# A change to a kernel

A Trainium2 kernel in raw Bass. Each change is traced through the code before it is run; then its result is given, and at the end why.

## The inputs

From the reference program:

~~~python
kernel_name = 'mk_recurrent_d1_jaxref_r4_9cc255'
~~~

The reference program's inputs, by name, type and shape:

~~~text
L0_attn_u: float32 [8, 1024, 256]
L0_attn_D: float32 [256]
L0_attn_Lambda_re: float32 [64]
L0_attn_Lambda_im: float32 [64]
L0_attn_log_dt: float32 [256]
L0_attn_W_re: float32 [256, 64]
L0_attn_W_im: float32 [256, 64]
L0_ffn_w_gate: float32 [704, 256]
L0_ffn_w_up: float32 [704, 256]
L0_ffn_w_down: float32 [256, 704]
~~~

## The kernel

This version passes the check below. Parts that the changes do not touch are left out, as marked.

~~~python
from contextlib import ExitStack
import numpy as np
import concourse.bass as bass
from concourse import mybir
F32 = mybir.dt.float32
F16 = mybir.dt.float16
BF16 = mybir.dt.bfloat16
U32 = mybir.dt.uint32
I32 = mybir.dt.int32
ALU = mybir.AluOpType
ACT = mybir.ActivationFunctionType
AX_X = mybir.AxisListType.X
AX_XY = mybir.AxisListType.XY
P = 128
SEQS, LSEQ, H = 8, 1024, 256
NT = SEQS * LSEQ // P
NP = NT // 2
BPS = LSEQ // P
TAPS = 128
NS = 64
I = 704
BLK = 16
NB = I // BLK
XB = H // BLK
KT = H // P
NC = 2 * (NB + XB)
RT = (I + P - 1) // P
NC11 = 2 * I // P
JO, JI = 8, 2
FH, FA = 4, 8
C2 = 2
NQ = H // C2
G8 = 8
EPS = 1e-5
TINY = 1e-12
SHRINK = 1.0 + 2.0 ** -22
XS = 2.0 ** 11
CS = 2.0 ** 8
MAGIC = 1.5 * 2.0 ** 23
SQ = 0.15625 * 2.0 ** 22
C0 = 1.375 * 2.0 ** 22
EXPONENT = 0x7F800000
EXP1 = 2.0 ** 23
PARTS = ((0, NQ // 2), (NQ // 2, NQ // 4 * 3), (NQ // 4 * 3, NQ))
class Steps:
    def __init__(self, eng, sem):
        self.eng, self.sem, self.n = eng, sem, 0
    def mark(self, ins):
        ins.then_inc(self.sem, 1)
        self.n = self.n + 1
        return ins
    def settle(self, upto=None):
        self.eng.wait_ge(self.sem, self.n if upto is None else upto)
def after(eng, sem, value):
    if not isinstance(value, int) or value > 0:
        eng.wait_ge(sem, value)
def build(nc, u, u_rev, D, Lre, Lim, logdt, Wre, Wim, wg, wu, wd, out):
    kpad = nc.dram_tensor("kpad", (H, 2, 3 * P), F16)
# ... lines 59 to 61 left out
    with ExitStack() as ctx:
        ctx.enter_context(nc.allow_non_contiguous_dma(reason="a small load of D"))
        def sb(name, shape, dt):
            return ctx.enter_context(nc.sbuf_tensor(name, shape, dt))
        def sem(name):
            return ctx.enter_context(nc.semaphore(name))
# ... lines 68 to 79 left out
        def carve(words):
            used[0] += words
            assert used[0] <= 14336
            return work[:, used[0] - words:used[0]]
# ... lines 84 to 88 left out
        LATE = used[0]
# ... lines 90 to 94 left out
        xhl = [xhl_words[:, 2 * H * i:2 * H * (i + 1)].bitcast(F16).rearrange("p (t c) -> p t c", t=2) for i in range(2)]
        xT_words = carve(4 * H)
        xT = [xT_words[:, 2 * H * i:2 * H * (i + 1)].bitcast(F16).rearrange("p (t c k) -> p t c k", t=2, c=4) for i in range(2)]
# ... lines 98 to 101 left out
        def small(words):
            su[0] += words
            assert su[0] <= 864
            return sm[:, su[0] - words:su[0]]
        HB, XH = slice(0, 2 * NB), slice(2 * NB, NC)
# ... lines 107 to 113 left out
        ps = ctx.enter_context(nc.psum_tensor("ps", [P, 4096], F32))
# ... lines 115 to 124 left out
        def by_two(tiles):
            return tiles.rearrange("p t (q c) -> p t q c", c=C2)
        def x_part(part, g):
            return xh[:, :, part, bass.ds(g * 4, 4), :].rearrange("p q t c -> p t q c")
# ... lines 129 to 149 left out
        k_free = sem("k_free")
        k_pad = sem("k_pad")
        k_zero = sem("k_zero")
        k_split = sem("k_split")
        k_dram = sem("k_dram")
        w_blk = sem("w_blk")
        k_max = sem("k_max")
# ... lines 157 to 170 left out
        w_tr = sem("w_tr")
        w_ca = sem("w_ca")
        con_ok = sem("con_ok")
        v_ok = sem("v_ok")
        q_ok = sem("q_ok")
        rn_ok = sem("rn_ok")
        nm_ok = sem("nm_ok")
        fl_ok = sem("fl_ok")
        ln_ok = sem("ln_ok")
        fl_in = sem("fl_in")
        k_am = sem("k_am")
        k_sc = sem("k_sc")
        a_xs = sem("a_xs")
        a_hi = sem("a_hi")
        a_lp = sem("a_lp")
        x_in = [sem(f"x_in{i}") for i in range(2)]
        x_n = sem("x_n")
        x_r = sem("x_r")
        x_hl = sem("x_hl")
        x_tp = sem("x_tp")
        x_tc = sem("x_tc")
        t_in = [sem(f"t_in{i}") for i in range(2)]
        cv_h = sem("cv_h")
        cv_e = sem("cv_e")
        gu_p = sem("gu_p")
        sg_a = sem("sg_a")
        h_v = sem("h_v")
        v_v = sem("v_v")
        sq_a = sem("sq_a")
        p2_v = sem("p2_v")
        gs_a = sem("gs_a")
        b6_v = sem("b6_v")
        tb_p = sem("tb_p")
        hl_v = sem("hl_v")
        hT_p = sem("hT_p")
        hT_a = sem("hT_a")
        dn_p = sem("dn_p")
        g_a = sem("g_a")
        o_in = sem("o_in")
        f_p = sem("f_p")
# ... lines 211 to 215 left out
        RW = RT * H
        WW = 2 * RW + 2 * I
        scr, late = [0], [LATE - 1024]
        def scratch(words):
            scr[0] += words
            assert scr[0] <= LATE - 1024
            return work[:, scr[0] - words:scr[0]]
        def lasting(words):
            late[0] += words
            assert late[0] <= LATE
            return work[:, late[0] - words:late[0]]
# ... lines 227 to 263 left out
        W_MATS = ((0, nbk), (nbk, 2 * nbk), (2 * nbk, WW // BLK))
        W_COLS = (slice(0, RW), slice(RW, 2 * RW), slice(2 * RW, WW))
# ... lines 266 to 272 left out
        def by_block(words, b0, b1):
            sc = wrs[:, b0:b1].rearrange("p (b k) -> p b k", k=1).to_broadcast([P, b1 - b0, BLK])
            return words.rearrange("p (b k) -> p b k", k=BLK), sc
        def part_of(cols, out, part, width, scale):
            q = r_f16[:, cols, :].rearrange("p (t b) k -> p t (b k)", b=width // BLK)
            o = out[:, :, part * width:(part + 1) * width]
            sc = scale[:, cols, :].rearrange("p c (o i) -> p c o i", o=1)
            return q, o, sc.to_broadcast([P, cols.stop - cols.start, JO, JI])
        def columns(x, ch):
            return slice(0 if ch else 2 * NB, NC if x else 2 * NB)
        def pieces(x, ch):
            c = columns(x, ch)
            if not ch:
                return [c]
            middle = NC // 2 if x else NB
            return [slice(0, middle), slice(middle, c.stop)]
        def pieces_before(it):
            return 2 * it + 1 if not isinstance(it, int) or it > 0 else it + 2
        C_GATE, C_FLOOR, C_DOWN, C_CONV, C_ROUND = range(5)
        w_out = []
        for n in range(8):
            mat, part, k = n // 4, n // 2 % 2, n % 2
            b = 512 * (n if n < 5 else n - 5)
            w_out.append((ps[:, b:b + I // 2].bitcast(F16), wgu[:, part, k, mat * I:mat * I + I]))
        DOWN_BANK = [512 * b for b in (4, 5, 6, 4, 5)]
        for n in range(5):
            dst, c0, chunks = (wdh, 4 * n, NC11) if n < 3 else (wdl, 4 * (n - 3), RT)
            c = min(4, chunks - c0)
            w_out.append((ps[:, DOWN_BANK[n]:DOWN_BANK[n] + 128 * c].bitcast(F16).rearrange("p (c h) -> p c h", h=H),
                          dst[:, c0:c0 + c, :]))
        block = ctx.enter_context(nc.Block())
        NF = NT // 4
        S_CONV = NP // 4
        PAIRS = (H // G8) // 3
        S_TAIL = S_CONV + 2 * PAIRS
        def groups_before(it):
            return min((it - S_CONV) // 2 * 3 + (it - S_CONV) % 2 * 2, H // G8) if it > S_CONV else 0
        def groups_of(it):
            return groups_before(it + 1) - groups_before(it)
        PEEL = 4
        TURNS = (2, 3, 0, 1)
        FIRST = NT // 4 - 2
        OPEN = (19, 24)
        LAST = ((NT - 8, NT - 6), (NT - 6, NT - 4), (NT - 4, NT - 2), (NT - 2, NT - 1), (NT - 1, NT))
        CLOSING = {S_TAIL: ((12, 0), (12, 1), (0, 2), (1, 2), (2, 2), (3, 2)),
                   S_TAIL + 1: ((4, 2), (5, 2), (6, 2), (7, 2)),
                   S_TAIL + 2: ((8, 2), (9, 2), (10, 2), (11, 2), (13, 0)),
                   S_TAIL + 3: ((12, 2), (13, 1), (13, 2))}
        @block.sync
        def _(sp):
            def load_x(p, par):
                after(sp, x_r, p - 1)
                sp.dma_start(xin[1 - par], u_t[:, bass.ds(p * 2, 2), :]).then_inc(x_in[par], 16)
            sp.dma_start(dt, bass.AP(logdt.tensor, logdt.offset, [[0, P], [1, H]])).then_inc(s_small, 16)
            for m, w in enumerate((Lre, Lim)):
                dst = (lre, lim)[m]
                for half in range(2):
                    sp.dma_start(dst[64 * half:64 * half + 64, :], w.rearrange("(n o) -> n o", o=1)).then_inc(s_small, 16)
            for m, w in enumerate((Wre, Wim)):
                for half in range(2):
                    sp.dma_start(wn[:, m, :, 64 * half:64 * half + 64],
                                 w.rearrange("(t p) n -> p t n", p=P)).then_inc(s_wn, 16)
            sp.wait_ge(s_const, 2)
            sp.dma_start(dk[0:P:FA, :], D.rearrange("(o g) -> o g", g=16)).then_inc(s_d, 16)
            for m, w in enumerate((wg, wu)):
                base = wraw[:, m * RW:(m + 1) * RW].rearrange("p (t k) -> p t k", k=H)
                sp.dma_start(base[:, 0:RT - 1, :], w[0:(RT - 1) * P, :].rearrange("(t p) k -> p t k", p=P)).then_inc(s_w, 16)
                sp.dma_start(base[0:I - (RT - 1) * P, RT - 1, :], w[(RT - 1) * P:I, :]).then_inc(s_w, 16)
            sp.dma_start(wraw[:, 2 * RW:].rearrange("p (t i) -> p t i", t=2),
                         wd.rearrange("(t p) i -> p t i", p=P)).then_inc(s_w, 16)
            for i in range(4):
                sp.dma_start(gbuf[:, 16 * i:16 * i + 16, :], urev[:, 16 * i:16 * i + 16, :]).then_inc(s_xa[i], 16)
            for p in range(2):
                load_x(p, p)
            sp.wait_ge(k_zero, 1)
            for lo in (0, 2 * P - 1):
                w = P - 1 if lo == 0 else P
                sp.dma_start(kpad.ap()[:, :, lo:lo + w].rearrange("(p a) b i -> p (a b) i", p=P),
                             zero.bitcast(F16).rearrange("p (r i) -> p r i", i=P)[:, :, 0:w]).then_inc(k_pad, 16)
            load_x(2, 0)
            def store_filter():
                sp.wait_ge(k_split, 3)
                for part, src in enumerate((kh, kl)):
                    for a in range(8):
                        sp.dma_start(
                            bass.AP(kpad, part * 3 * P + P - 1 + 16 * a, [[16 * 6 * P, 16], [6 * P, 16], [1, 16]]),
                            src[a:P:FA, :].rearrange("p (g b) -> p g b", b=16)).then_inc(k_dram, 16)
            def load_t(n, par):
                after(sp, cv_h, n - 1)
                sp.dma_start(tpl[par], bass.AP(kpad, n * (4 * 6 * P), [[1, P], [3 * P, 8], [1, 2 * P]])
                             ).then_inc(t_in[par], 16)
            def copy_input(i):
                if i < SEQS - 1:
                    sp.dma_start(out[i:i + 1], u[i:i + 1]).then_inc(o_in, 16)
            for it in range(PEEL):
                load_x(it + 3, (it + 1) % 2)
                if it == 2:
                    store_filter()
                copy_input(it)
            for it in range(PEEL, S_CONV):
                load_x(it + 3, (it + 1) % 2)
                copy_input(it)
            sp.wait_ge(k_pad, 32)
            sp.wait_ge(k_dram, 16 * 16)
            sp.wait_ge(w_ca, 13)
            load_t(0, 0)
            sp.wait_ge(x_hl, 2 * S_CONV + 4)
            load_t(1, 1)
            with sp.Fori(0, PAIRS - 1) as q:
                for par in range(2):
                    load_x(q * 2 + (S_CONV + par + 3), 1 - par)
                    for k in range(4 - 2 * par):
                        load_t(q * 6 + (4 * par + k + 2), k % 2)
            for it in range(S_TAIL - 2, NP - 3):
                load_x(it + 3, (it + 1) % 2)
                for n in range(2 * groups_before(it) + 2, min(2 * groups_before(it + 1) + 2, H // 4)):
                    load_t(n, n % 2)
            for n in range(2 * groups_before(NP - 3) + 2, H // 4):
                load_t(n, n % 2)
            sp.wait_ge(cv_h, H // 4)
            sp.dma_start(u_last, u_t[:, NT - 8:NT, :]).then_inc(u_in, 16)
            for n, (t0, t1) in enumerate(LAST):
                sp.wait_ge(f_t, n + 1)
                sp.dma_start(out_t[:, t0:t1, :], gbuf[:, t0:t1, :]).then_inc(f_st, 16)
            sp.wait_ge(f_st, 16 * len(LAST))
        @block.gpsimd
        def _(pool):
            own = Steps(pool, pool_n)
            nc.gpsimd.memset(dk, 0.0).then_inc(s_const, 1)
            for t in (id16[:], id32):
                own.mark(nc.gpsimd.memset(t, 0.0))
                own.settle()
                own.mark(nc.gpsimd.affine_select(out=t, in_=t, compare_op=ALU.not_equal, fill=1.0, base=0,
                                                 pattern=[[-1, P]], channel_multiplier=1))
            own.mark(nc.gpsimd.memset(flip, 0.0))
            own.settle()
            own.mark(nc.gpsimd.affine_select(out=flip, in_=flip, compare_op=ALU.not_equal, fill=1.0, base=1 - P,
# ... lines 410 to 412 left out
            def tables(it, x, ch):
                cols = columns(x, ch)
                pool.wait_ge(b6_v, it + 1)
                after(pool, hl_v, it - 1)
                pool.wait_ge(x_hl, it * 2 + 4 if x else 2 * NP)
                if ch:
                    after(pool, p2_v, it - 1)
                    own.mark(nc.gpsimd.tensor_scalar(ei.bitcast(I32), mt.bitcast(I32), 1.0 / EXP1, None, ALU.mult))
                if x:
                    own.mark(nc.gpsimd.tensor_scalar(s_[:, XH], b6[:, XH], XS, None, ALU.mult))
                if ch:
                    own.settle()
# ... lines 425 to 435 left out
                if ch:
                    after(pool, gs_a, it - 1)
                    nc.gpsimd.tensor_scalar(p2.bitcast(I32), ei.bitcast(I32), EXP1, None, ALU.mult).then_inc(p2_v, 1)
            def a_low(g):
                pool.wait_ge(a_hi, g + 1)
                nc.gpsimd.tensor_tensor(x_part(1, g), by_two(gbuf[:, 4 * g:4 * g + 4, :]), x_part(0, g), ALU.subtract
                                        ).then_inc(a_lp, 1)
            def gated(n, part):
                q0, q1 = PARTS[part]
                pool.wait_ge(g_a, n * 4 + 4)
                pool.wait_ge(cv_e, q1 * C2 // G8)
                gc = by_two(gbuf[:, 4 * n:4 * n + 4, :])[:, :, q0:q1, :]
                yc = yv[:, q0:q1, 4 * n:4 * n + 4, :].rearrange("p q t c -> p t q c")
                nc.gpsimd.tensor_tensor(gc, gc, yc, ALU.mult).then_inc(f_p, 1)
            def add_out(t0, t1):
                nc.gpsimd.dma_start(out_t[:, t0:t1, :], gbuf[:, t0:t1, :], accum_op=ALU.add).then_inc(f_out, 16)
# ... lines 452 to 474 left out
            def some_gated(it):
                room = 4
                ready = [(n, part) for n, part in todo if 4 * n + 3 <= it * 2 - 5 and it >= OPEN[part]]
                for n, part in sorted(ready, key=lambda job: (job[1], job[0])):
                    room -= 2 if part == 0 else 1
                    if room < 0:
                        break
                    gated(n, part)
                    todo.remove((n, part))
                    made[0] += 1
            def closing_gated(it):
                assert not todo
                for n, part in CLOSING[it]:
                    gated(n, part)
                    made[0] += 1
                    if part == 2 and n % 2:
                        stores.append(n // 2 * 8)
            def some_stores():
                if stores:
                    pool.wait_ge(f_p, made[0])
                    if sent[0] == 0:
                        pool.wait_ge(o_in, 16 * (SEQS - 1))
                for t0 in stores:
                    add_out(t0, t0 + 8)
                    sent[0] += 1
                stores.clear()
            for it in range(NP + 1):
                tables(it, it < NP - 2, it >= 1)
                some_stores()
                if it < NP - 2:
                    pool.wait_ge(x_hl, 2 * (it + 3))
                elif it < NP:
                    pool.wait_ge(hl_v, it)
                if it < S_CONV:
                    a_low(it * 2)
                    a_low(it * 2 + 1)
                if OPEN[0] <= it < S_TAIL:
                    some_gated(it)
                elif S_TAIL <= it < NP:
                    closing_gated(it)
                    if it == NP - 1:
# ... lines 516 to 519 left out
        def _(act):
            def a_scale(g):
                for t in range(4):
                    tile = gbuf[:, bass.ds(g * 4 + t, 1), :].rearrange("p o h -> p (o h)")
                    ins = nc.scalar.activation(tile, tile, ACT.Identity, scale=rs_c[:, bass.ds(g * 4 + t, 1)],
                                               bias=nm_c[:, bass.ds(g * 4 + t, 1)])
                ins.then_inc(a_xs, 1)
            def a_high(g, count):
                act.wait_ge(a_xs, count)
                if isinstance(g, int) and g == 0:
                    act.wait_ge(k_max, 1)
                    act.wait_ge(w_ca, 13)
                nc.scalar.activation(x_part(0, g), by_two(gbuf[:, bass.ds(g * 4, 4), :]), ACT.Copy).then_inc(a_hi, 1)
            def x_norm(p, par):
                act.wait_ge(x_in[par], (p - par) * 8 + 16)
                for t in range(2):
                    tile = xin[1 - par][:, t, :]
                    ins = nc.scalar.activation(tile, tile, ACT.Identity, scale=rstd[:, bass.ds(p * 2 + t, 1)],
                                               bias=nmr[:, bass.ds(p * 2 + t, 1)])
                ins.then_inc(x_n, 1)
            def x_copy(p, par):
                act.wait_ge(x_tp, p + 1)
                after(act, gu_p, p * 2 - 2)
                nc.scalar.copy(xT[par], p_xT).then_inc(x_tc, 1)
            def h_copy(n, par, src=p_hT):
                act.wait_ge(hT_p, n + 1)
                after(act, dn_p, n - 1)
                nc.scalar.copy(hT[par], src).then_inc(hT_a, 1)
            def silu_gate(m):
                act.wait_ge(gu_p, m + 1)
                after(act, h_v, m)
                nc.scalar.activation(sg, p_gu[:, 0:I], ACT.Silu, scale=con[:, C_GATE:C_GATE + 1]).then_inc(sg_a, 1)
            def silu_out(n, t, par, src=None):
                act.wait_ge(dn_p, n + 1)
                nc.scalar.activation(gbuf[:, bass.ds(n, 1), :].rearrange("p o h -> p (o h)"),
                                     p_dn[:, t, :] if src is None else src, ACT.Silu,
                                     scale=gsc[par][:, t:t + 1]).then_inc(g_a, 1)
            def square(it, pp, x, ch, n):
                if n == 0:
                    after(act, hl_v, it - 1)
                    after(act, x_hl, it * 2 + 4 if x else 2 * NP)
                c = pieces(x, ch)[n]
                act.wait_ge(v_v, pieces_before(it) + (n + 1))
                nc.scalar.activation(d_bf[:, c], by_blk[pp][:, c], ACT.Square,
                                     scale=float(SQ ** 0.5)).then_inc(sq_a, 1)
            def down_scale(p, par):
                act.wait_ge(p2_v, p + 1)
                after(act, g_a, p * 2 - 2)
                nc.scalar.activation(gsc[par], p2, ACT.Copy, scale=con[:, C_DOWN:C_DOWN + 1]).then_inc(gs_a, 1)
            def y_copy(c8):
                act.wait_ge(cv_h, c8 * 2 + 2)
                nc.scalar.activation(yv[:, bass.ds(c8 * 4, 4), :, :].rearrange("p q t c -> p q c t"),
                                     p_cv.rearrange("p (q c) t -> p q c t", c=C2), ACT.Copy,
                                     scale=con[:, C_CONV:C_CONV + 1]).then_inc(cv_e, 1)
            def step(it, par, x, xt, xn, gu, ch, td, a2=False, cv=0, c0=None, td1=True, first=True, more=None):
                if td:
                    h_copy(it * 2 - 4, 0)
                if a2 and first:
                    a_scale(it * 2)
                if gu and first:
                    silu_gate(it * 2)
                square(it, 1 - par, x, ch, 0)
                if ch:
                    square(it, 1 - par, x, ch, 1)
                if td and td1:
                    if a2:
                        after(act, a_lp, it)
                    silu_out(it * 2 - 5, 1, 1 - par)
                if xt:
                    x_copy(it + 1, 1 - par)
                if cv:
                    y_copy(c0)
                if xn:
                    x_norm(it + 3, 1 - par)
                if a2:
                    scaled = it + 7 if isinstance(it, int) and it < 2 else it + (NT // 8 + 1)
                    if not first:
                        a_high(it * 2, scaled)
                if more is not None:
                    a_scale(more)
                if gu:
                    silu_gate(it * 2 + 1)
                if td:
                    h_copy(it * 2 - 3, 1)
                if a2:
                    if first:
                        a_high(it * 2, scaled)
                    a_high(it * 2 + 1, scaled)
                if td:
                    if a2:
                        act.wait_ge(a_lp, it)
                    silu_out(it * 2 - 4, 0, par)
                if ch:
                    down_scale(it - 1, 1 - par)
                if cv == 2:
                    y_copy(c0 + 1)
            act.wait_ge(s_small, 16 * 5)
            nc.scalar.activation(dt, dt, ACT.Exp).then_inc(k_exp, 1)
# ... lines 618 to 655 left out
            def weights_out(ns):
                for n in ns:
                    act.wait_ge(w_tr, n + 1)
                    src, dst = w_out[n]
                    nc.scalar.copy(dst, src).then_inc(w_ca, 1)
            def high(m):
                act.wait_ge(w_g, m + 1)
                nc.scalar.copy(gu_hi[m], wraw[:, W_COLS[m]]).then_inc(w_h, 1)
            high(0)
            act.wait_ge(k_pad, 32)
            x_norm(1, 1)
            a_scale(7)
            high(1)
            weights_out(range(0, 6))
            square(-2, 1, True, False, 0)
            weights_out(range(6, 8))
            a_scale(9)
            x_copy(0, 0)
            a_scale(11)
            act.wait_ge(w_g, 3)
            for k in range(2):
                nc.scalar.copy(dn_hi[k], dn_src).then_inc(w_h, 1)
            a_scale(0)
            square(-1, 0, True, False, 0)
            weights_out(range(8, 11))
            x_norm(2, 0)
            act.wait_ge(w_lo, 3)
            silu_gate(0)
            weights_out(range(11, 13))
            x_copy(1, 1)
            act.wait_ge(k_sc, 1)
            nc.scalar.activation(kt, kt, ACT.Copy, scale=mxs).then_inc(k_split, 1)
            act.wait_ge(k_split, 1)
            nc.scalar.copy(kh, kt).then_inc(k_split, 1)
            for it in range(PEEL):
                step(it, it % 2, True, it >= 1, True, True, it >= 1, it >= 2, a2=True, td1=it >= 3, first=it >= 1,
                     more=13 if it == 1 else None)
                if it == 1:
                    a_scale(15)
            with act.Fori(0, (S_CONV - PEEL) // 2) as q:
                for par in range(2):
                    step(q * 2 + (PEEL + par), par, True, True, True, True, True, True, a2=True)
            act.wait_ge(con_ok, 1)
            with act.Fori(0, PAIRS) as q:
                for par in range(2):
                    step(q * 2 + (S_CONV + par), par, True, True, True, True, True, True, cv=2 - par, c0=q * 3 + 2 * par)
            for it in range(S_TAIL, NP - 2):
                step(it, it % 2, True, True, it < NP - 3, True, True, True, cv=groups_of(it), c0=groups_before(it))
            step(NP - 2, 0, False, True, False, True, True, True)
            step(NP - 1, 1, False, False, False, True, True, True)
            h_copy(NT - 4, 0)
            silu_out(NT - 5, 1, 1)
            square(NP, 1, False, True, 0)
            h_copy(NT - 3, 1)
            square(NP, 1, False, True, 1)
            silu_out(NT - 4, 0, 0)
            silu_out(NT - 3, 1, 0, p_dn2)
            down_scale(NP - 1, 1)
            for t in range(2):
                h_copy(NT - 2 + t, t, (p_hT, p_hT2)[t])
            for t in range(2):
                silu_out(NT - 2 + t, t, 1, (None, p_dn2)[t])
        @block.vector
        def _(dve):
            own = Steps(dve, dve_n)
            V = nc.vector
            def scales(it, pp, x, ch):
                cols = columns(x, ch)
# ... lines 724 to 729 left out
                own.settle()
                floor = fl_p if ch else fl
                own.mark(V.scalar_tensor_tensor(s_[:, cols], bm[:, cols], SHRINK / 6.0, floor[:, cols], ALU.mult, ALU.max))
                own.settle()
                own.mark(V.reciprocal(rs[:, cols], s_[:, cols]))
            def scales_and_largest(it, pp, x, ch):
# ... lines 736 to 744 left out
                if ch:
                    own.mark(ins)
                    own.settle()
                    V.tensor_reduce(mt, b6[:, HB].rearrange("p (t b) -> p t b", t=2), AX_X, ALU.max).then_inc(b6_v, 1)
                else:
                    ins.then_inc(b6_v, 1)
                    dve.wait_ge(b6_v, it + 1)
                own.mark(V.reciprocal(rs_p[:, cols], b6[:, cols]))
            def inverse(pp, x, ch, rs=rs):
                own.settle()
                for c in pieces(x, ch):
                    v = by_blk[pp][:, c]
                    sc = rs[:, c].rearrange("p (c k) -> p c k", k=1).to_broadcast([P, c.stop - c.start, BLK])
                    V.tensor_tensor(v, v, sc, ALU.mult).then_inc(v_v, 1)
            def twice(cols):
                return s_[:, cols].rearrange("p (c i) -> p c i", i=1).to_broadcast([P, cols.stop - cols.start, JI])
            def scale_hi(cols):
                own.settle()
                own.mark(V.tensor_scalar(shi[:, cols, :], twice(cols), XS, None, ALU.mult))
                own.settle()
            def scale_lo(cols):
                own.mark(V.scalar_tensor_tensor(slo[:, cols, :], twice(cols), XS, shi[:, cols, :], ALU.mult, ALU.subtract))
            def round_a(it, pp, n, c):
                dve.wait_ge(sq_a, pieces_before(it) + (n + 1))
                v = by_blk[pp][:, c]
                own.mark(V.scalar_tensor_tensor(v, d_bf[:, c], C0, v, ALU.add, ALU.subtract))
            def round_b(pp, c, seen):
                own.settle(seen)
                return V.scalar_tensor_tensor(r_f16[:, c], d_bf[:, c], C0, by_blk[pp][:, c], ALU.add, ALU.subtract)
            def x_parts(p, par):
                dve.wait_ge(x_r, p + 1)
                after(dve, x_tp, p - 1)
                for part, scale in enumerate((shi, slo)):
                    q, o, sc = part_of(XH, xhl[par], part, H, scale)
                    V.tensor_tensor(o, q, sc, ALU.mult).then_inc(x_hl, 1)
            def x_first(p):
                scales(p - 2, 1 - p, True, False)
                inverse(1 - p, True, False)
            def x_second(p):
                scale_hi(XH)
                scale_lo(XH)
                round_a(p - 2, 1 - p, 0, XH)
                round_b(1 - p, XH, own.n).then_inc(x_r, 1)
                own.settle()
            def h_mult(m, t, par):
                dve.wait_ge(sg_a, m + 1)
                V.tensor_tensor(vb[par][:, I * t:I * t + I], sg, p_gu[:, I:2 * I], ALU.mult).then_inc(h_v, 1)
            def h_parts(p, par, only=(0, 1)):
                own.settle()
                after(dve, hT_p, p * 2 - 2)
                t0, t1 = only[0], only[-1] + 1
                for part, scale in enumerate((shi, slo)):
                    q, o, sc = part_of(slice(NB * t0, NB * t1), hilo[par][:, t0:t1], part, I, scale)
                    ins = V.tensor_tensor(o, q, sc, ALU.mult)
                    own.mark(ins) if part == 0 else ins.then_inc(hl_v, 1)
            own.mark(V.memset(fl[:, XH], TINY))
            own.mark(V.memset(fl[:, HB], 0.0))
# ... lines 802 to 840 left out
            for m, (a, b) in enumerate(W_MATS):
                ins = V.tensor_reduce(mxi[:, m:m + 1], wbm[:, a:b], AX_X, ALU.max)
                own.mark(ins) if m < 2 else ins.then_inc(w_max, 1)
            def statistics(i):
                dve.wait_ge(s_xa[i], 16)
                for t in range(NT // 4 * i, NT // 4 * (i + 1)):
                    own.mark(V.bn_stats(stt[:, t * 6:t * 6 + 6], gbuf[:, t, :]))
            def largest_of_rows(made, n, done):
                dve.wait_ge(made, 1)
                own.mark(V.tensor_reduce(mrow[0:n, 0:1], p_row[0:n, :], AX_X, ALU.max))
                own.settle()
                V.tensor_copy(row[0:n, :], mrow[0:n, 0:1].to_broadcast([n, P])).then_inc(done, 1)
# ... lines 853 to 860 left out
            own.settle()
            own.mark(V.tensor_scalar(mean, mean, 0.5, None, ALU.mult))
            own.mark(V.scalar_tensor_tensor(rq, rq, 0.25, rq, ALU.mult, ALU.mult))
            own.mark(V.tensor_scalar(va, va, 1.0 / H, EPS, ALU.mult, ALU.add))
            own.settle()
            V.tensor_tensor(va, va, rq, ALU.add).then_inc(v_ok, 1)
            def powers(cols):
                own.mark(V.tensor_scalar(mxo[:, cols], p_all[:, cols], 1e-30, None, ALU.max))
                own.settle()
                own.mark(V.tensor_scalar(mp2[:, cols].bitcast(U32), mxo[:, cols].bitcast(U32), EXPONENT, None,
                                         ALU.bitwise_and))
                own.settle()
                own.mark(V.reciprocal(minv[:, cols], mp2[:, cols]))
# ... lines 874 to 900 left out
            def round_matrix(m):
                v, d = wraw[:, W_COLS[m]], w_d16[m]
                dve.wait_ge(w_sq, m + 1)
                own.settle()
                own.mark(V.scalar_tensor_tensor(v, d, C0, v, ALU.add, ALU.subtract))
                own.settle()
                own.mark(V.scalar_tensor_tensor(v, d, C0, v, ALU.add, ALU.subtract))
                own.settle()
                q, sc = by_block(v, W_MATS[m][0], W_MATS[m][1])
                V.tensor_tensor(q, q, sc, ALU.mult).then_inc(w_g, 1)
            def low(m):
                lo, src, hi = ((gu_lo[0], wraw[:, W_COLS[0]], gu_hi[0]), (gu_lo[1], wraw[:, W_COLS[1]], gu_hi[1]),
                               (dn_lo, dn_src, dn_hi[0]))[m]
                dve.wait_ge(w_h, m + 1)
                V.tensor_tensor(lo, src, hi, ALU.subtract).then_inc(w_lo, 1)
# ... lines 916 to 944 left out
            own.settle()
            V.tensor_scalar(con[:, C_CONV:C_CONV + 1], mp2[:, 3:4], 1.0 / (XS * CS), None, ALU.mult).then_inc(con_ok, 1)
            V.tensor_scalar(mxs, minv[:, 3:4], XS, None, ALU.mult).then_inc(k_sc, 1)
            def step(it, par, x, gu, ch, first=True):
                pp = 1 - par
                cols, parted = columns(x, ch), pieces(x, ch)
                scales_and_largest(it, pp, x, ch)
                inverse(pp, x, ch, rs_p)
                if gu and first:
                    h_mult(it * 2, 0, par)
                for n, c in enumerate(parted):
                    round_a(it, pp, n, c)
                last = round_b(pp, cols, own.n)
                dve.wait_ge(tb_p, it + 1)
                if x:
                    last.then_inc(x_r, 1)
                else:
                    own.mark(last)
                if ch:
                    if x:
                        dve.wait_ge(x_r, it + 3)
                    h_parts(it - 1, pp)
                if x:
                    own.settle()
                    x_parts(it + 2, par)
                if gu:
                    h_mult(it * 2 + 1, 1, par)
            dve.wait_ge(fl_in, 2)
            for it in range(PEEL):
                start = own.n
                step(it, it % 2, True, True, it >= 1, it >= 1)
            per_step = own.n - start
            def loop(s0, s1):
                start = own.n
                with dve.Fori(0, (s1 - s0) // 2) as q:
                    for par in range(2):
                        own.n = q * (2 * per_step) + (start + par * per_step)
                        step(q * 2 + (s0 + par), par, True, True, True)
                own.n = start + per_step * (s1 - s0)
            loop(PEEL, NP - 2)
            step(NP - 2, 0, False, True, True)
            step(NP - 1, 1, False, True, True)
            def gate_y(t0, t1):
                dve.wait_ge(g_a, t1)
                gc = by_two(gbuf[:, t0:t1, :])
                return V.tensor_tensor(gc, gc, yv[:, :, t0:t1, :].rearrange("p q t c -> p t q c"), ALU.mult)
            def finish(n):
                t0, t1 = LAST[n]
                gate_y(t0, t1).then_inc(f_y, 1)
                dve.wait_ge(f_y, n + 1)
                V.tensor_tensor(gbuf[:, t0:t1, :], gbuf[:, t0:t1, :], u_last[:, t0 - (NT - 8):t1 - (NT - 8), :], ALU.add
                                ).then_inc(f_t, 1)
            scales_and_largest(NP, 1, False, True)
            inverse(1, False, True, rs_p)
            dve.wait_ge(cv_e, H // G8)
            dve.wait_ge(u_in, 16)
            for t, c in enumerate(pieces(False, True)):
                round_a(NP, 1, t, c)
                own.mark(round_b(1, c, own.n))
# ... lines 1004 to 1009 left out
        def _(pe):
            T = nc.tensor
# ... lines 1012 to 1032 left out
            def transposed_gate_up(n):
                mat, part, k = n // 4, n // 2 % 2, n % 2
                pe.wait_ge((w_h, w_lo)[part], mat + 1)
                src = (st_hi, st_lo)[part].rearrange("p (m t k c) -> p m t k c", m=2, t=RT, k=KT)
                dst = w_out[n][0]
                for t in range(RT):
                    w = min(P, I - t * P)
                    last = T.transpose(dst[:, t * P:t * P + w], src[0:w, mat, t, k, :], id16[0:w, 0:w])
                last.then_inc(w_tr, 1)
            def transposed_down(n):
                pe.wait_ge(*((w_h, 4) if n < 3 else (w_lo, 3)))
                src, c0, chunks = (sd_hi, 4 * n, NC11) if n < 3 else (sd_lo, 4 * (n - 3), RT)
                dst = ps[:, DOWN_BANK[n]:DOWN_BANK[n] + 512].bitcast(F16).rearrange("p (c h) -> p c h", h=H)
                for c in range(c0, min(c0 + 4, chunks)):
                    for t in range(2):
                        last = T.transpose(dst[:, c - c0, t * P:t * P + P], src[:, t, c * P:c * P + P], id16[:])
                last.then_inc(w_tr, 1)
            for n in range(0, 8):
                if n >= 5:
                    pe.wait_ge(w_ca, n - 4)
                transposed_gate_up(n)
            def x_transpose(p, par):
                pe.wait_ge(x_hl, p * 2 + 2)
                after(pe, x_tc, p)
                after(pe, hT_a, p * 2 - 5)
                for t in range(2):
                    for c in range(4):
                        last = T.transpose(p_xT[:, t, c, :], xhl[par][:, t, c * P:c * P + P], id16[:])
                last.then_inc(x_tp, 1)
            def gate_up(m, t, par, first):
                if first is not None:
                    pe.wait_ge(x_tc, first)
                after(pe, h_v, m)
                spans = [(0, 512), (512, 1024), (1024, 2 * I)]
                todo = [(0, 0), (0, 1), (1, 0), (1, 1), (2, 0), (3, 0)]
                for n, (c, part) in enumerate(todo):
                    for a, b in spans:
                        last = T.matmul(p_gu[:, a:b], xT[par][:, t, c, :], wgu[:, part, c % 2, a:b],
                                        start=(n == 0), stop=(n == len(todo) - 1))
                last.then_inc(gu_p, 1)
            def h_transpose(n, t, par, dst=p_hT, copied=None):
                after(pe, hT_a, n if dst is p_hT else n - 1)
                if copied is not None:
                    pe.wait_ge(x_tc, copied)
                for c in range(NC11):
                    last = T.transpose(dst[:, c, :], hilo[par][:, t, c * P:c * P + P], id16[:])
                last.then_inc(hT_p, 1)
            def down(n, t, dst=None):
                dst = p_dn[:, t, :] if dst is None else dst
                pe.wait_ge(hT_a, n + 1)
                if dst is not p_dn2:
                    after(pe, g_a, n)
                for c in range(NC11):
                    T.matmul(dst, hT[t][:, c, :], wdh[:, c, :], start=(c == 0), stop=False)
                for c in range(RT):
                    last = T.matmul(dst, hT[t][:, c, :], wdl[:, c, :], start=False, stop=(c == RT - 1))
                last.then_inc(dn_p, 1)
            def conv(c8, half):
                pe.wait_ge(t_in[half], c8 * 16 + 16)
                if half == 0:
                    after(pe, cv_e, c8)
                for c in range(4):
                    col = xh[:, (c8 * 4 + half * 2) + c // 2, :, :, c % 2]
                    dst = p_cv[:, 4 * half + c, :]
                    dst1 = dst.rearrange("p (s b) -> p s b", b=BPS)[:, :, 1:BPS]
                    for n, (tp, xp) in enumerate(((0, 0), (0, 1), (1, 0))):
                        T.matmul(dst, tpl[half][:, 2 * c + tp, 0:P], col[:, xp, :],
                                 start=(n == 0), stop=False)
                    for n, (tp, xp) in enumerate(((0, 0), (0, 1), (1, 0))):
                        before = col[:, xp, :].rearrange("p (s b) -> p s b", b=BPS)[:, :, 0:BPS - 1]
                        last = T.matmul(dst1, tpl[half][:, 2 * c + tp, P:2 * P], before, start=False, stop=(n == 2))
                last.then_inc(cv_h, 1)
            def keep_running(count):
                for n in range(count):
                    T.matmul(ps[:, 1024:1024 + H], id16[:], wdh[:, n % NC11, :], start=True, stop=True)
            def step(it, par, x, gu, td, cv=0):
                if td:
                    pe.wait_ge(hl_v, it - 1)
                    h_transpose(it * 2 - 4, 0, par, copied=min(it + 1, NP))
                if gu:
                    gate_up(it * 2, 0, par, it + 1)
                if x:
                    x_transpose(it + 1, 1 - par)
                if cv:
                    pe.wait_ge(a_lp, NT // 4)
                    conv(groups_before(it), 0)
                if td and it > 2:
                    down(it * 2 - 5, 1)
                if cv:
                    conv(groups_before(it), 1)
                if gu:
                    gate_up(it * 2 + 1, 1, par, None)
                if td:
                    h_transpose(it * 2 - 3, 1, par, copied=it + 2 if x else None)
                if cv == 2:
                    conv(groups_before(it) + 1, 0)
                if td:
                    down(it * 2 - 4, 0)
                if cv == 2:
                    conv(groups_before(it) + 1, 1)
            x_transpose(0, 0)
            pe.wait_ge(w_ca, 8)
            gate_up(0, 0, 0, 1)
            pe.wait_ge(w_pad, 1)
            transposed_down(0)
            pe.wait_ge(k_free, 1)
            transposed_down(1)
            pe.wait_ge(k_max, 1)
            T.transpose(p_row[0:1, :], mxi[:, 3:4], id32).then_inc(k_row1, 1)
            transposed_down(2)
            pe.wait_ge(k_one, 1)
            T.transpose(p_all[:, 3:4], row[0:1, :], id32[0:1, 0:1]).then_inc(k_all, 1)
            pe.wait_ge(w_ca, 9)
            transposed_down(3)
            pe.wait_ge(w_ca, 10)
            transposed_down(4)
            x_transpose(1, 1)
            gate_up(1, 1, 0, None)
            pe.wait_ge(w_ca, 13)
            for it in range(1, NP - 1):
                step(it, it % 2, True, True, it >= 2, groups_of(it) if it >= S_CONV else 0)
            step(NP - 1, 1, False, True, True)
            step(NP, 0, False, False, True)
            down(NT - 3, 1, p_dn2)
            pe.wait_ge(h_v, NT)
            for t in range(2):
                keep_running(6 + 2 * t)
                pe.wait_ge(hl_v, NP + t)
                h_transpose(NT - 2 + t, t, 1, (p_hT, p_hT2)[t])
            for t in range(2):
                if t == 1:
                    pe.wait_ge(g_a, NT - 2)
                down(NT - 2 + t, t, (None, p_dn2)[t])
_INS = ["L0_attn_u", "L0_attn_D", "L0_attn_Lambda_re", "L0_attn_Lambda_im", "L0_attn_log_dt", "L0_attn_W_re",
        "L0_attn_W_im", "L0_ffn_w_gate", "L0_ffn_w_up", "L0_ffn_w_down"]
def kernel(**inputs):
    import concourse.bacc as bacc
    from concourse.bass_utils import run_bass_kernel_spmd
    nc = bacc.Bacc("TRN2", target_bir_lowering=False, num_devices=1)
    arrays = {name: np.ascontiguousarray(inputs[name]) for name in _INS}
    u = _INS[0]
    rev = np.ascontiguousarray(arrays[u].reshape(NT, P, H)[:, ::-1])
    args = []
    for name in _INS:
        a = arrays[name]
        args.append(nc.dram_tensor(name, a.shape, mybir.dt.from_np(a.dtype), kind="ExternalInput").ap())
    arrays["u_rev"] = rev
    args.insert(1, nc.dram_tensor("u_rev", rev.shape, F32, kind="ExternalInput").ap())
    out = nc.dram_tensor("out", (SEQS, LSEQ, H), F32, kind="ExternalOutput").ap()
# ... lines 1182 to 1185 left out
~~~

## The check

Each version is built for the chip and then run in the instruction-level simulator with its race detector on. The run must end, and the outputs must be finite and agree with the reference within bounds. A version can fail by a data race, a semaphore race, a deadlock, NaN or inf, wrong values, a read of memory that it has not written, or a refusal by the build. The simulator fills memory that was never written with NaN and refuses most reads of bytes that still belong to an earlier tile.

## Change 1, to the kernel above

~~~diff
--- before.py
+++ after.py
@@ -189,6 +189,7 @@
         x_hl = sem("x_hl")
         x_tp = sem("x_tp")
         x_tc = sem("x_tc")
+        x_td = [sem(f"x_td{i}") for i in range(2)]
         t_in = [sem(f"t_in{i}") for i in range(2)]
         cv_h = sem("cv_h")
         cv_e = sem("cv_e")
@@ -364,31 +365,29 @@
             def copy_input(i):
                 if i < SEQS - 1:
                     sp.dma_start(out[i:i + 1], u[i:i + 1]).then_inc(o_in, 16)
-            for it in range(PEEL):
-                load_x(it + 3, (it + 1) % 2)
+            def x_transpose(p):
+                sp.wait_ge(x_hl, p * 2 + 2)
+                sp.wait_ge(gu_p, p * 2 - 2)
+                sp.dma_start_transpose(xT[p % 2].rearrange("p t c k -> p (t c) k"),
+                                       xhl[p % 2].rearrange("p t c -> p (t c)")).then_inc(x_td[p % 2], 16)
+            for it in range(NP - 2):
+                if it < NP - 3:
+                    load_x(it + 3, (it + 1) % 2)
+                x_transpose(it + 2)
                 if it == 2:
                     store_filter()
-                copy_input(it)
-            for it in range(PEEL, S_CONV):
-                load_x(it + 3, (it + 1) % 2)
-                copy_input(it)
-            sp.wait_ge(k_pad, 32)
-            sp.wait_ge(k_dram, 16 * 16)
-            sp.wait_ge(w_ca, 13)
-            load_t(0, 0)
-            sp.wait_ge(x_hl, 2 * S_CONV + 4)
-            load_t(1, 1)
-            with sp.Fori(0, PAIRS - 1) as q:
-                for par in range(2):
-                    load_x(q * 2 + (S_CONV + par + 3), 1 - par)
-                    for k in range(4 - 2 * par):
-                        load_t(q * 6 + (4 * par + k + 2), k % 2)
-            for it in range(S_TAIL - 2, NP - 3):
-                load_x(it + 3, (it + 1) % 2)
-                for n in range(2 * groups_before(it) + 2, min(2 * groups_before(it + 1) + 2, H // 4)):
-                    load_t(n, n % 2)
-            for n in range(2 * groups_before(NP - 3) + 2, H // 4):
-                load_t(n, n % 2)
+                if it < S_CONV:
+                    copy_input(it)
+                if it == S_CONV - 1:
+                    sp.wait_ge(k_pad, 32)
+                    sp.wait_ge(k_dram, 16 * 16)
+                    sp.wait_ge(w_ca, 13)
+                    load_t(0, 0)
+                if it == S_CONV:
+                    load_t(1, 1)
+                if it >= S_CONV:
+                    for n in range(2 * groups_before(it) + 2, min(2 * groups_before(it + 1) + 2, H // 4)):
+                        load_t(n, n % 2)
             sp.wait_ge(cv_h, H // 4)
             sp.dma_start(u_last, u_t[:, NT - 8:NT, :]).then_inc(u_in, 16)
             for n, (t0, t1) in enumerate(LAST):
@@ -571,7 +570,7 @@
                 nc.scalar.activation(yv[:, bass.ds(c8 * 4, 4), :, :].rearrange("p q t c -> p q c t"),
                                      p_cv.rearrange("p (q c) t -> p q c t", c=C2), ACT.Copy,
                                      scale=con[:, C_CONV:C_CONV + 1]).then_inc(cv_e, 1)
-            def step(it, par, x, xt, xn, gu, ch, td, a2=False, cv=0, c0=None, td1=True, first=True, more=None):
+            def step(it, par, x, xn, gu, ch, td, a2=False, cv=0, c0=None, td1=True, first=True, more=None):
                 if td:
                     h_copy(it * 2 - 4, 0)
                 if a2 and first:
@@ -585,8 +584,6 @@
                     if a2:
                         after(act, a_lp, it)
                     silu_out(it * 2 - 5, 1, 1 - par)
-                if xt:
-                    x_copy(it + 1, 1 - par)
                 if cv:
                     y_copy(c0)
                 if xn:
@@ -688,21 +685,21 @@
             act.wait_ge(k_split, 1)
             nc.scalar.copy(kh, kt).then_inc(k_split, 1)
             for it in range(PEEL):
-                step(it, it % 2, True, it >= 1, True, True, it >= 1, it >= 2, a2=True, td1=it >= 3, first=it >= 1,
+                step(it, it % 2, True, True, True, it >= 1, it >= 2, a2=True, td1=it >= 3, first=it >= 1,
                      more=13 if it == 1 else None)
                 if it == 1:
                     a_scale(15)
             with act.Fori(0, (S_CONV - PEEL) // 2) as q:
                 for par in range(2):
-                    step(q * 2 + (PEEL + par), par, True, True, True, True, True, True, a2=True)
+                    step(q * 2 + (PEEL + par), par, True, True, True, True, True, a2=True)
             act.wait_ge(con_ok, 1)
             with act.Fori(0, PAIRS) as q:
                 for par in range(2):
-                    step(q * 2 + (S_CONV + par), par, True, True, True, True, True, True, cv=2 - par, c0=q * 3 + 2 * par)
+                    step(q * 2 + (S_CONV + par), par, True, True, True, True, True, cv=2 - par, c0=q * 3 + 2 * par)
             for it in range(S_TAIL, NP - 2):
-                step(it, it % 2, True, True, it < NP - 3, True, True, True, cv=groups_of(it), c0=groups_before(it))
-            step(NP - 2, 0, False, True, False, True, True, True)
-            step(NP - 1, 1, False, False, False, True, True, True)
+                step(it, it % 2, True, it < NP - 3, True, True, True, cv=groups_of(it), c0=groups_before(it))
+            step(NP - 2, 0, False, False, True, True, True)
+            step(NP - 1, 1, False, False, True, True, True)
             h_copy(NT - 4, 0)
             silu_out(NT - 5, 1, 1)
             square(NP, 1, False, True, 0)
@@ -773,7 +770,10 @@
                 return V.scalar_tensor_tensor(r_f16[:, c], d_bf[:, c], C0, by_blk[pp][:, c], ALU.add, ALU.subtract)
             def x_parts(p, par):
                 dve.wait_ge(x_r, p + 1)
-                after(dve, x_tp, p - 1)
+                if isinstance(p, int) and p < 4:
+                    after(dve, x_tp, p - 1)
+                else:
+                    dve.wait_ge(x_td[par], (p - par) * 8 - 16)
                 for part, scale in enumerate((shi, slo)):
                     q, o, sc = part_of(XH, xhl[par], part, H, scale)
                     V.tensor_tensor(o, q, sc, ALU.mult).then_inc(x_hl, 1)
@@ -1061,7 +1061,10 @@
                 last.then_inc(x_tp, 1)
             def gate_up(m, t, par, first):
                 if first is not None:
-                    pe.wait_ge(x_tc, first)
+                    if first <= 2:
+                        pe.wait_ge(x_tc, first)
+                    else:
+                        pe.wait_ge(x_td[par], (first - 1 - par) * 8)
                 after(pe, h_v, m)
                 spans = [(0, 512), (512, 1024), (1024, 2 * I)]
                 todo = [(0, 0), (0, 1), (1, 0), (1, 1), (2, 0), (3, 0)]
@@ -1105,14 +1108,12 @@
             def keep_running(count):
                 for n in range(count):
                     T.matmul(ps[:, 1024:1024 + H], id16[:], wdh[:, n % NC11, :], start=True, stop=True)
-            def step(it, par, x, gu, td, cv=0):
+            def step(it, par, gu, td, cv=0):
                 if td:
                     pe.wait_ge(hl_v, it - 1)
-                    h_transpose(it * 2 - 4, 0, par, copied=min(it + 1, NP))
+                    h_transpose(it * 2 - 4, 0, par, copied=2)
                 if gu:
                     gate_up(it * 2, 0, par, it + 1)
-                if x:
-                    x_transpose(it + 1, 1 - par)
                 if cv:
                     pe.wait_ge(a_lp, NT // 4)
                     conv(groups_before(it), 0)
@@ -1123,7 +1124,7 @@
                 if gu:
                     gate_up(it * 2 + 1, 1, par, None)
                 if td:
-                    h_transpose(it * 2 - 3, 1, par, copied=it + 2 if x else None)
+                    h_transpose(it * 2 - 3, 1, par, copied=2)
                 if cv == 2:
                     conv(groups_before(it) + 1, 0)
                 if td:
@@ -1150,9 +1151,9 @@
             gate_up(1, 1, 0, None)
             pe.wait_ge(w_ca, 13)
             for it in range(1, NP - 1):
-                step(it, it % 2, True, True, it >= 2, groups_of(it) if it >= S_CONV else 0)
-            step(NP - 1, 1, False, True, True)
-            step(NP, 0, False, False, True)
+                step(it, it % 2, True, it >= 2, groups_of(it) if it >= S_CONV else 0)
+            step(NP - 1, 1, True, True)
+            step(NP, 0, False, True)
             down(NT - 3, 1, p_dn2)
             pe.wait_ge(h_v, NT)
             for t in range(2):
~~~

### Trace

1. The diff, hunk by hunk.
 - New semaphores `x_td[0..1]`.
 - SP: the `Fori` and the prologue waits become one unrolled `for it in range(NP - 2)`. Each trip does `load_x(it + 3)`, a new `x_transpose(it + 2)` (DMA transpose of `xhl[p % 2]` into `xT[p % 2]`), `copy_input`, then filter loads `load_t` into `tpl[par]`.
 - ACT: `step` loses `xt` and its `x_copy`; the call sites lose an argument.
 - DVE: `x_parts` waits on `x_td[par]` for p >= 4 instead of `x_tp`.
 - PE: `gate_up` waits on `x_td[par]` for first >= 3. `step` loses `x_transpose`; `h_transpose` uses `copied=2`.

2. Constants: NT = 64, NP = 32, S_CONV = 8, PAIRS = 32 // 3 = 10, S_TAIL = 28. `groups_before(8)` = 0, `groups_before(9)` = 2, `groups_before(10)` = 3. So `groups_of(8)` = 2 and `groups_of(9)` = 1.

3. Is the transpose operand legal and of the right layout? `xhl[i]` is fp16 [128, 2, 512], viewed as [128, 1024]. `xT[i]` is fp16 [128, 2, 4, 128], viewed as [128, 8, 128]. Chunk j = 4t + c of the source becomes `xT[:, t, c, :]`, as the PE version did with `p_xT[:, t, c, :]`. The Trainium skill's DMA engine page asks for a transpose issued from SP or ACT, a 2-byte dtype, an SBUF destination and partitions in multiples of 16; all hold. Only SP issues transposes in the printed lines, so its warning about two transposing streams is not met. The exact builder semantics are not printed.

4. WAR on `xT`: transpose p overwrites pair p-2's buffer. The wait is `sp.wait_ge(gu_p, p * 2 - 2)`. `gate_up(2(p-2)+1)` is the (2p-2)-th increment, since PE issues m = 0, 1, 2, ... in order. For p = 2 it is 2, for p = 17 it is 32, for p = 31 it is 60. The earlier ACT copies for p = 0 and 1 are ordered through `x_tc` and then `gu_p`. Closed by that wait.

5. RAW on `xT`: `pe.wait_ge(x_td[par], (first - 1 - par) * 8)` with first = it + 1. For it = 2 it is 16 (p = 2), for it = 3 it is 16 on `x_td[1]` (p = 3), for it = 31 it is 240, that is 15 transposes for p = 3, 5, ..., 31. it = 1 takes `x_tc` >= 2, met by the remaining `x_copy(1, 1)`. Counts agree.

6. WAR on `xhl`: `x_parts(4, 0)` waits 32 - 16 = 16 (p = 2 landed); `x_parts(5, 1)` 16 (p = 3); `x_parts(6, 0)` 32. For p = 2 and 3 the PE transposes 0 and 1 still increment `x_tp`. Could two transposes share one `x_td` in flight? Transpose p+2 needs `gu_p` >= 2p+2, which needs the gate_up that consumed transpose p, so no.

7. PE and ACT removals. With `x_transpose` gone from `step`, `p_xT` is used only for p = 0 and 1, and `copied=2` covers both copies. `x_norm` still waits `x_in`; `silu_gate` still waits `gu_p`. The PSUM layout lines are left out, but nothing new touches PSUM.

8. The new in-order coupling on SP is next: each load in trip `it` now sits behind that trip's waits on `x_hl` and `gu_p`. Could a load sit behind a wait that the load itself enables? First `load_x`. Trip it waits `x_r` >= it + 2, then the transpose waits `gu_p` >= 2(it+2) - 2 = 2it + 2, that is `gate_up(2it + 1)` in PE step it. That gate_up needs `h_v` >= 2it + 1, from `h_mult(2it, ...)` in DVE step it. DVE step it takes the normalised x of pair it + 2 (its exact wait is in left-out lines of `scales`/`scales_and_largest`); that load was issued in trip it - 1 ahead of `x_transpose(it + 1)`. ACT's `x_norm(it + 3)` in step it needs the load issued in trip it before the transpose. No cycle here.

9. Now `load_t` at the start of the convolution. Trip it = 7: `x_transpose(9)` waits `x_hl` >= 20 and `gu_p` >= 16, which is `gate_up(15)`, the last gate_up of PE step 7. PE step 7 has no conv, so this is met; then `load_t(0, 0)` is issued and `t_in[0]` reaches 16.

10. Trip it = 8: `load_x(11, 1)`, then `x_transpose(10)` waits `x_hl` >= 22 and `gu_p` >= 18. Only after it comes `if it == S_CONV: load_t(1, 1)`. PE step 8 in program order, with cv = 2:
 - `h_transpose(12, ...)`
 - `gate_up(16, ...)`, which brings `gu_p` to 17
 - `conv(0, 0)`, which waits `t_in[0]` >= 16: met
 - `down(11, 1)`
 - `conv(0, 1)`, whose first line is `pe.wait_ge(t_in[half], c8 * 16 + 16)` = `t_in[1]` >= 16
 - `gate_up(17, ...)`, which would bring `gu_p` to 18.

11. Is there another issuer of `t_in[1]` before that? `load_t` is called only at it = 7 with n = 0, at it = 8 with n = 1, and in the range loop from n = 2, all after `x_transpose(10)` except n = 0. In the old code `load_t(1, 1)` waited only `x_hl` >= 20, with no wait on `gu_p`. Is 18 reachable otherwise? Only `last.then_inc(gu_p, 1)` in `gate_up` raises it, and m = 17 is the eighteenth call. PE's waits stand in its own stream, so `gate_up(17)` is not issued past the `conv(0, 1)` wait; the Trainium skill's TensorE page limits PE reordering to LDWEIGHTS and keeps matmuls in program order.

12. So SP waits for `gu_p` 18, behind which lies the load PE needs; PE waits for `t_in[1]` 16, behind which lies the matmul SP needs. Both counts are fixed, so timing does not change it. ACT and DVE then starve: `silu_gate(17)` needs `gu_p` 18.

13. Remaining places, briefly. `load_t(5)` in trip 8 waits `cv_h` >= 4, which comes from PE step 8 alone, so it would have been no cycle by itself. `store_filter` after `x_transpose(4)` waits only `k_split`; nothing on the `x_transpose(4)` path in the printed lines depends on `kpad`.

14. Weighing: the data orders around `xT` and `xhl` close. A refusal of the transpose operands by the builder is possible but unsupported by any printed rule. The cycle between `x_transpose(10)` on SP and `conv(0, 1)` on PE is certain on every schedule. The forecast is a deadlock in step 8, at the first convolution group.

Verdict before the run: it deadlocks (chance of passing: 3 in 100).

### Result

The version deadlocked.

~~~text
DeadlockException: Deadlock detected!
simulate(): machine quiescent with 41 timeline(s) still parked — deadlock:
  core 0 I-151: parked on SemWait { wait: SyncWait { sync_type: semaphore, id: 173, ant_name: Some("gu_p"), wait_mode: sem_ge_imm, wait_value: Some(18), wait_reg: None }, receive_overhead_ns: 0 }
  core 0 I-2655: parked on SemWait { wait: SyncWait { sync_type: semaphore, id: 174, ant_name: Some("sg_a"), wait_mode: sem_ge_reg, wait_value: None, wait_reg: Some("DVE_tmp_2615") }, receive_overhead_ns: 7 }
  core 0 I-3779: parked on SemWait { wait: SyncWait { sync_type: semaphore, id: 170, ant_name: Some("t_in1"), wait_mode: sem_ge_imm, wait_value: Some(16), wait_reg: None }, receive_overhead_ns: 29 }
~~~

## Trying a fix

Steps 10 to 12 already found this fault: I-151, parked on `gu_p` >= 18, is SP's wait in `x_transpose(10)`, and I-3779, parked on `t_in1` >= 16, is PE's wait in `conv(0, 1)`. The repair must issue `load_t(1, 1)` before `x_transpose(10)`.

~~~diff
--- before.py
+++ after.py
@@ -384,5 +384,4 @@
                     sp.wait_ge(w_ca, 13)
                     load_t(0, 0)
-                if it == S_CONV:
                     load_t(1, 1)
                 if it >= S_CONV:
~~~

In trip 7 `load_t(1, 1)` follows `x_transpose(9)`, whose wait `x_hl` >= 20 is the one it had before the change. Later loads fit: tiles 2 and 3 are needed only after `gate_up(17)`, and 4 and 5 are issued in trip 8, before `x_transpose(11)`; the pattern repeats every two trips. The risk is a fault that the deadlock hid, such as the chunk order of `dma_start_transpose` or a race through left-out buffers. A pass is likelier. Chance of passing: 82 in 100.

The patched version passed the check.

The run confirms that the patched version ends, with values in bounds and no race reported; it was not run on a chip. The patch cures the fault: `load_t(1, 1)` moves ahead of the wait that PE could not satisfy, and the DMA transposes stay. It adds no threshold, for `x_transpose(9)` has already waited for `x_hl` 20. It gives up nothing of the change, and the printed lines show no other load to move. The try's "must" is too strict: placing `conv(0, 1)` after `gate_up(17)` on PE would break this cycle too (not run).

## Why change 1 failed

A wait cannot be met by an increment queued behind another engine's wait, if that wait needs something queued behind the first. This comes from the code. Before the change SP issued `load_t(1, 1)` after its `x_hl` wait, with no `gu_p` wait ahead of it. The Trainium skill's hang page lists unsatisfiable semaphore waits as a cause of hangs, so a chip would hang as well (not run).

The trace in hindsight. The forecast was right, by the true cause; steps 10 to 12 decided it. Step 1's "Each trip does `load_x(it + 3)`" is false: `if it < NP - 3` leaves out it = 29, and the last copy goes out in trip 6 (`if i < SEQS - 1`), while filter loads begin only in trip 7. Step 8's "each load in trip `it` now sits behind that trip's waits" is false for `load_x`, which precedes `x_transpose(it + 2)`; the same step later says so itself. Step 8 also rested partly on left-out lines of `scales`. What step 12 says `silu_gate(17)` needs is true, but ACT stops earlier: in step 8 it comes to `y_copy(0)`, which waits for `cv_h` 2 from `conv(0, 1)`, before it comes to `silu_gate(17)`. The patched version settles for the simulator step 3's doubt about the transpose operands, and that the new `x_td` waits suffice there.

To carry over. When a new wait is put on an in-order queue, list what is queued behind it and check whether the increment that it waits for needs any of that first, directly or through other engines.
